# A change to a kernel

A Trainium2 kernel in raw Bass. Each change is traced through the code before it is run; then its result is given, and at the end why.

## The inputs

The reference program's inputs, by name, type and shape:

~~~text
x: float32 [16, 256, 128]
ctx_1024: float32 [16, 64, 128]
fside_BxSxS2_0: float32 [16, 256, 64]
mask_BxS2_ik0: int32 [16, 64]
mask_1x1xSxS2_ik0: int32 [1, 1, 256, 64]
mask_SxS2_bk1: bool [256, 64]
mask_BxS2_bf0: bool [16, 64]
g_xattn: float32 [4]
g_ffn: float32 [4]
L0_xattn_Wq_w: float32 [128, 128]
L0_xattn_Wq_b: float32 [128]
L0_xattn_Wk_w: float32 [128, 128]
L0_xattn_Wk_b: float32 [128]
L0_xattn_Wv_w: float32 [128, 128]
L0_xattn_Wv_b: float32 [128]
L0_xattn_Wo_w: float32 [128, 128]
L0_xattn_Wo_b: float32 [128]
L0_ffn_gate_w: float32 [8, 128]
L0_ffn_W1: float32 [8, 128, 512]
L0_ffn_b1: float32 [8, 512]
L0_ffn_W2: float32 [8, 512, 128]
L0_ffn_b2: float32 [8, 128]
L0_ffn_sW1: float32 [128, 512]
L0_ffn_sb1: float32 [512]
L0_ffn_sW2: float32 [512, 128]
L0_ffn_sb2: float32 [128]
L1_xattn_w_q: float32 [128, 128]
L1_xattn_b_q: float32 [128]
L1_xattn_w_k: float32 [128, 128]
L1_xattn_b_k: float32 [128]
L1_xattn_w_v: float32 [128, 128]
L1_xattn_b_v: float32 [128]
L1_xattn_w_o: float32 [128, 128]
L1_xattn_b_o: float32 [128]
L1_ffn_weight: float32 [128, 128]
L2_xattn_Wq: float32 [128, 128]
L2_xattn_bq: float32 [128]
L2_xattn_Wk: float32 [128, 128]
L2_xattn_bk: float32 [128]
L2_xattn_Wv: float32 [128, 128]
L2_xattn_bv: float32 [128]
L2_xattn_Wo: float32 [128, 128]
L2_xattn_bo: float32 [128]
L2_ffn_w_gate: float32 [128, 16]
L2_ffn_w_noise: float32 [128, 16]
L2_ffn_W1: float32 [16, 128, 256]
L2_ffn_b1: float32 [16, 256]
L2_ffn_W2: float32 [16, 256, 128]
L2_ffn_b2: float32 [16, 128]
L3_xattn_Wq: float32 [128, 128]
L3_xattn_bq: float32 [128]
L3_xattn_Wk: float32 [128, 128]
L3_xattn_bk: float32 [128]
L3_xattn_Wv: float32 [128, 128]
L3_xattn_bv: float32 [128]
L3_xattn_Wo: float32 [128, 128]
L3_xattn_bo: float32 [128]
L3_ffn_switch_w: float32 [128, 8]
L3_ffn_switch_b: float32 [8]
L3_ffn_w1: float32 [8, 128, 512]
L3_ffn_b1: float32 [8, 512]
L3_ffn_w2: float32 [8, 512, 128]
L3_ffn_b2: float32 [8, 128]
~~~

## The kernel

This version passes the check below. Parts that the changes do not touch are left out, as marked.

~~~python
from contextlib import ExitStack
import numpy as np
import concourse.bass as bass
from concourse import mybir
ALU = mybir.AluOpType
ACT = mybir.ActivationFunctionType
AXX = mybir.AxisListType.X
AXXY = mybir.AxisListType.XY
F32 = mybir.dt.float32
I32 = mybir.dt.int32
U32 = mybir.dt.uint32
U8 = mybir.dt.uint8
P = 128
B, S, SK, D = 16, 256, 64, 128
NH, DK = 16, 8
NT = B * S // P
CH = 4
NC = NT // CH
CT = CH * P
QT = S // P
GH = 4
NG = NH // GH
NP = NH // 2
LAYERS = 4
E0, F0 = 8, 512
CHOICES = (2, 1)
HT = NT // 2
HALF = tuple(-(-(c * HT + E0 - 1) // (2 * CH)) * 2 * CH for c in CHOICES)
GROUPS = tuple(2 * tiles // CH for tiles in HALF)
ROWS = max(HALF) * P
E2, F2 = 4, 256
EPS = 1e-5
NEG = -float(2 ** 100)
LAST = 8
class Count:
    def __init__(self, sem, base):
        self.sem, self.base = sem, base
# ... lines 38 to 48 stand in the diff
        self.up, self.act = up, act
# ... lines 50 to 56 stand in the diff
def build(nc, ins, out, sorted_x, sorted_y):
    ctx = ExitStack()
    with ctx:
        def sb(name, shape, dt=F32):
            return ctx.enter_context(nc.sbuf_tensor(name, shape, dt))
        def pb(name, shape=(P, 512)):
            return ctx.enter_context(nc.psum_tensor(name, list(shape), F32))
        def sem(name):
            return ctx.enter_context(nc.semaphore(name))
        x = sb("x", [P, NT, D])
        xnT = sb("xnT", [P, NT * P])
        ctxT = sb("ctxT", [P, (B + 1) * SK])
        ident = sb("ident", [P, P])
        hmask = sb("hmask", [P, GH, SK])
        wat = sb("wat", [P, LAYERS, 4, D])
        bqk = sb("bqk", [P, LAYERS, 2])
        bvh = sb("bvh", [P, LAYERS, D])
        bo = sb("bo", [1, LAYERS, D])
        ones1 = sb("ones1", [1, P])
        tg = sb("tg", [P, 2 * LAYERS])
        bias1 = sb("bias1", [P, B, QT, SK])
        bias2 = sb("bias2", [P, QT, SK])
        bias3 = sb("bias3", [P, B, QT, SK])
        mk1 = sb("mk1", [P, B, SK], I32)
        mk2 = sb("mk2", [P, QT, SK], I32)
        mk3 = sb("mk3", [P, QT, SK], U8)
        kp3 = sb("kp3", [P, B, SK], U8)
        pen3 = sb("pen3", [P, QT, SK])
# ... lines 85 to 88 left out
        gw = sb("gw", [P, 2, E0])
        swb = sb("swb", [P, E0])
        w21 = sb("w21", [P, E2, F2])
        w22 = sb("w22", [P, E2, F2 // P, D])
        b21 = sb("b21", [P, E2, F2 // P])
        b22 = sb("b22", [P, E2, D])
        b2c = sb("b2c", [P, D])
        gc2 = sb("gc2", [P, E2])
        wq4 = sb("wq4", [P, D])
        wab = sb("wab", [P, 4])
        wtn = sb("wtn", [P, 2, D])
        mmean = sb("mmean", [P, P])
        st = sb("st", [P, NT, 6])
        mean = sb("mean", [P, NT])
        vr = sb("vr", [P, 4, NT])
        xn = sb("xn", [P, 2, CH, D])
        xrows = sb("xrows", [P, NT, D])
        czero = sb("czero", [P, 2, 3, SK])
        qTs = sb("qTs", [P, 2, S])
        kblk = sb("kblk", [P, 2, GH, SK])
        vblk = sb("vblk", [P, 2, NP, 4 * DK])
        sbs = sb("sbs", [P, 2, NH * SK])
# ... lines 111 to 117 stand in the diff
        xs = sbs[:, 0, :].rearrange("p (s n) -> p s n", s=2)
        hT = sp[:].rearrange("p j n -> p (j n)").rearrange("p (s f n) -> p s f n", s=2, f=F0 // P)
        wcopy = sp[:].rearrange("p j (w f n) -> p j w f n", w=2, f=F0 // P)
        b1copy = sb("b1copy", [P, CH, F0 // P])
        b2copy = sb("b2copy", [P, 2, CH, D])
        xg = sbs[:, 0, :].rearrange("p (s n) -> p s n", s=2)
        xgT = sbs[:, 1, :].rearrange("p (s n) -> p s n", s=2)
        hs = pT[:, 0].rearrange("p a q -> p (a q)").rearrange("p (s f n) -> p s f n", s=2, f=F0 // P)
        yb = pT[:, 1].rearrange("p a q -> p (a q)").rearrange("p (s n) -> p s n", s=2)
        pen1, pkp = (xrows[:, k * NT // 4:(k + 1) * NT // 4, :].rearrange("p t d -> p (t d)").rearrange("p (b k) -> p b k", b=B) for k in range(2))
        fetched = xrows
        xstage = sb("xstage", [P, 2, CH, D])
        tri = sb("tri", [P, P])
        onesm = sb("onesm", [P, P])
        zeros = sb("zeros", [P, CT])
        pTf = pT[:].rearrange("p s a q -> p (s a q)")
        rt = pTf[:, 0:5 * NT * E0].rearrange("p (k t e) -> p k t e", k=5, t=NT)
        upto = pTf[:, 5 * NT * E0:8 * NT * E0].rearrange("p (k h t e) -> p k h t e", k=2, h=2, e=E0)
        tsum = sb("tsum", [P, 2, 2, E0 // 2 + E0])
        first_row = sb("first_row", [P, NT])
        tile_no = sb("tile_no", [1, max(GROUPS) * CH])
        ended = b2copy[0:1].rearrange("p s t d -> p (s t d)")[:, 0:max(GROUPS) * CH * E0].rearrange("p (n e) -> p n e", e=E0)
# ... lines 140 to 148 left out
        psM = pb("psM")
        psO = pb("psO", (P, 2, 512))
        ld = {n: sem("ld_" + n) for n in "x ctx const attw mask ffn0 ffn1 ffn2 ffn3 gate zero".split()}
# ... lines 152 to 155 left out
        router = dict(zip((1, 7), stages("router", dict(xs=NC, kept=NC), 2)))
        LN = [Stage(**ln[n], **router.get(n, {})) for n in range(2 * LAYERS)]
        att = stages("att", ATT_STEPS, LAYERS)
        added = [{}] + stages("att", KEYS_STEPS, LAYERS - 1)
        AT = [Stage(**att[l], **added[l]) for l in range(LAYERS)]
        FF = [Stage(**stages(f"ffn{n}", dict.fromkeys(names.split(), 0), 1)[0])
# ... lines 162 to 179 left out
        block = ctx.enter_context(nc.Block())
        def x_done(n):
            l, ffn = divmod(n, 2)
            if not ffn:
                return AT[l].x(NT)
            return FF[l].x({0: 2 * NC, 1: NC, 2: NC * (E2 + 1), 3: NC}[l])
        def tile_of(b, qt):
            return b * QT + qt
# ... lines 188 to 211 left out
        def _(sp_):
            sp_.dma_start(x[:], ins["x"].rearrange("(t p) d -> p t d", p=P)).then_inc(ld["x"], 16)
            sp_.dma_start(ctxT[:, 0:B * SK], ins["ctxT"]).then_inc(ld["ctx"], 16)
            sp_.dma_start(ident[:], ins["ident"]).then_inc(ld["const"], 16)
            sp_.dma_start(hmask[:], ins["hmask"]).then_inc(ld["const"], 16)
            sp_.dma_start(iota8[:], ins["iota8"].partition_broadcast(P)).then_inc(ld["const"], 16)
            for l in range(LAYERS):
                sp_.dma_start(wat[:, l], ins["wat"][l].rearrange("w i o -> i w o")).then_inc(ld["attw"], 16)
            sp_.dma_start(bqk[:], ins["bqk"]).then_inc(ld["attw"], 16)
            sp_.wait_ge(s_setup, 2)
            for h in range(2):
                sp_.dma_start(bvh[64 * h:64 * h + 64, :, h * D // 2:(h + 1) * D // 2],
                              ins["bv"][:, h].partition_broadcast(P // 2)).then_inc(ld["attw"], 16)
            sp_.dma_start(bo[:], ins["bo"].partition_broadcast(1)).then_inc(ld["attw"], 16)
# ... lines 226 to 269 left out
        def ln_vector(dve, n):
            q = LN[n]
            if n == 0:
                dve.wait_ge(ld["x"], 16)
                with dve.Fori(0, NC) as c:
                    statistics(0, c * CH, CH)
            else:
                s, v = x_done(n - 1)
                dve.wait_ge(s, v)
            dve.wait_ge(s_stat, (n + 1) * NT)
            even, odd = st[:, :, 0:3], st[:, :, 3:6]
            v, y, a, b_ = (vr[:, k] for k in range(4))
            done = [RN_STEPS * n]
            def step(op):
                done[0] += 1
                op.then_inc(s_rn, 1)
                dve.wait_ge(s_rn, done[0])
            step(nc.vector.tensor_tensor(b_, even[:, :, 1], odd[:, :, 1], ALU.subtract))
            step(nc.vector.tensor_tensor(b_, b_, b_, ALU.mult))
            step(nc.vector.tensor_tensor(v, even[:, :, 2], odd[:, :, 2], ALU.add))
            step(nc.vector.scalar_tensor_tensor(v, b_, D / 4.0, v, ALU.mult, ALU.add))
            step(nc.vector.tensor_scalar(v, v, 1.0 / D, EPS, ALU.mult, ALU.add))
            step(nc.vector.tensor_tensor(mean[:], even[:, :, 1], odd[:, :, 1], ALU.add))
            step(nc.vector.tensor_scalar(mean[:], mean[:], 0.5, None, ALU.mult))
            dve.wait_ge(*q.std(1))
            step(nc.vector.reciprocal(y, a))
            step(nc.vector.tensor_tensor(b_, y, y, ALU.mult))
            step(nc.vector.tensor_tensor(b_, b_, v, ALU.mult))
            step(nc.vector.tensor_scalar(b_, b_, -0.5, 1.5, ALU.mult, ALU.add))
            step(nc.vector.tensor_tensor(y, y, b_, ALU.mult))
            step(nc.vector.scalar_tensor_tensor(a, mean[:], -1.0, y, ALU.mult, ALU.mult))
            def chunk(c, s, first):
                if not first:
                    dve.wait_ge(*q.xt(c - 1))
                    if n in (1, 7):
                        dve.wait_ge(*q.kept(c - 1))
                for t in range(CH - 1):
                    op = nc.vector.tensor_scalar(xn[:, s, t, :], x[:, bass.ds(c * CH + t, 1), :], mean[:, bass.ds(c * CH + t, 1)],
                                                 y[:, bass.ds(c * CH + t, 1)], ALU.subtract, ALU.mult)
                op.then_inc(q.xn.sem, 1)
            for s in range(2):
                chunk(s, s, True)
            with dve.Fori(1, NC // 2) as i:
                for s in range(2):
                    chunk(i * 2 + s, s, False)
        def ln_scalar(act, n, router, after_first=None):
            q = LN[n]
            act.wait_ge(s_rn, RN_STEPS * n + 5)
            nc.scalar.activation(vr[:, 2], vr[:, 0], ACT.Sqrt).then_inc(q.std.sem, 1)
            def normalise(c, s, first):
                if not first:
                    act.wait_ge(*q.xt(c - 1))
                    if router is not None:
                        act.wait_ge(*q.kept(c - 1))
                tile = c * CH + CH - 1
                nc.scalar.activation(xn[:, s, CH - 1, :], x[:, bass.ds(tile, 1), :].rearrange("p a d -> p (a d)"), ACT.Identity,
                                     bias=vr[:, 2, bass.ds(tile, 1)], scale=vr[:, 1, bass.ds(tile, 1)]).then_inc(q.xa.sem, 1)
            def evac(c, s, first):
                act.wait_ge(*q.xt(c + 1))
                ps = psO[:, s, :]
                nc.scalar.activation(xnT[:, bass.ds(c * CT, CT)], ps, ACT.Copy).then_inc(q.xnT.sem, 1)
                if router is not None:
                    if not first:
                        act.wait_ge(s_lg[router], c - 1)
                    nc.scalar.activation(xs[:, s, :], ps, ACT.Copy).then_inc(q.xs.sem, 1)
# ... lines 335 to 348 left out
        def ln_tensor(pe, n, router, after_first=None, before_last=None):
            q = LN[n]
            def logits(c, s):
                pe.wait_ge(*q.xs(c + 1))
                for t in range(CH):
                    mm = nc.tensor.matmul(psM[:, bass.ds((c * CH + t) * E0, E0)], xs[:, s, t * P:(t + 1) * P],
                                          gw[:, router, :], start=True, stop=True)
                mm.then_inc(s_lg[router], 1)
            def chunk(c, s, first):
                pe.wait_ge(*q.xn(c + 1))
                pe.wait_ge(*q.xa(c + 1))
                if not first:
                    pe.wait_ge(*(q.xnT if router is None else q.xs)(c - 1))
                ps = psO[:, s, :]
                for t in range(CH):
                    mm = nc.tensor.transpose(ps[:, t * P:(t + 1) * P], xn[:, s, t, :], ident[:])
                mm.then_inc(q.xt.sem, 1)
# ... lines 366 to 378 left out
        def units(eng, unit, tail):
            for k in range(2 * QT):
                unit(k, k // QT, k // QT, k % QT, k)
            with eng.Fori(1, B // 2 - 1) as i:
                for j in range(2 * QT):
                    unit(i * (2 * QT) + j, i * 2 + j // QT, j // QT, j % QT, None)
            for k in range(NT - 2 * QT, NT + tail):
                unit(k, k // QT, k // QT % 2, k % QT, k)
        def known(k, low, high=NT + 2):
            return k is None or low <= k < high
        def att_tensor(pe, l):
            q = AT[l]
            sdone = q.sub if l == 0 else q.added
            def queries(b):
                nc.tensor.matmul(psM[:, 0:S], wat[:, l, 0, :], xnT[:, bass.ds(b * S, S)], start=True, stop=True).then_inc(q.qp.sem, 1)
            def keys_values(b, s):
                pe.wait_ge(*q.ctx(b + 1))
                nc.tensor.matmul(psM[:, S:S + SK], wat[:, l, 1, :], czero[:, s, 1, :], start=True, stop=True)
                for h in range(2):
                    at = S + SK + h * D // 2
                    mm = nc.tensor.matmul(psM[:, at:at + D // 2], czero[:, s, 1 - h:3 - h, :].rearrange("p a k -> p (a k)"),
                                          wat[:, l, 2, h * D // 2:(h + 1) * D // 2], start=True, stop=True)
                mm.then_inc(q.kv.sem, 1)
            def scores(b, s, first):
                pe.wait_ge(*q.qT(b + 1))
                pe.wait_ge(*q.kblk(b + 1))
                if not first:
                    pe.wait_ge(*sdone(2 * b))
                for g in range(NG):
                    r = slice(32 * g, 32 * g + 32)
                    for qt in range(QT):
                        mm = nc.tensor.matmul(psS[:, g, qt * 256:qt * 256 + 256], qTs[r, s, qt * P:(qt + 1) * P],
                                              kblk[r, s, :, :].rearrange("p h k -> p (h k)"), start=True, stop=True)
                mm.then_inc(q.scores.sem, 1)
            def transpose_rows(u, j, h, first):
                if not first:
                    pe.wait_ge(*q.pT(2 * u + h))
                for i in range(4):
                    p = 4 * h + i
                    mm = nc.tensor.transpose(psT[:, i * P:(i + 1) * P], sp[:, j, p * P:(p + 1) * P], ident[:])
                mm.then_inc(q.t.sem, 1)
            def times_values(u, s, qt, h):
                pe.wait_ge(*q.pT(2 * u + h + 1))
                for g in (2 * h, 2 * h + 1):
                    for pp in range(2):
                        a = 2 * g + pp
                        mm = nc.tensor.matmul(psO[32 * g:32 * g + 32, qt, 0:P], vblk[:, s, a, :], pT[:, qt, a, :],
                                              start=(pp == 0), stop=(pp == 1), tile_position=(0, 32 * g))
                if h:
                    mm.then_inc(q.o.sem, 1)
            def unit(u, b, s, qt, k):
                j = 2 * s + qt
                last_s = s if qt else 1 - s
                if known(k, 0, NT):
                    pe.wait_ge(*q.prob(u + 1))
                    transpose_rows(u, j, 0, k == 0)
# ... lines 435 to 440 stand in the diff
                    if known(k, 3):
                        pe.wait_ge(*q.x(u - 2))
                    pe.wait_ge(*q.vblk(b + qt))
                    times_values(u - 1, last_s, 1 - qt, 0)
                if known(k, 0, NT):
                    transpose_rows(u, j, 1, False)
                if known(k, 1, NT + 1):
                    times_values(u - 1, last_s, 1 - qt, 1)
                if known(k, 2):
                    pe.wait_ge(*q.attnT(u - 1))
                    nc.tensor.matmul(psO[:, qt, 256:256 + D], attnT[:, qt, :], wat[:, l, 3, :], start=True, stop=False)
                    nc.tensor.matmul(psO[:, qt, 256:256 + D], ones1[:, :], bo[:, l, :], start=False, stop=True).then_inc(q.y.sem, 1)
                if qt == 0 and known(k, 0, NT - 2 * QT):
                    scores(b + 2, s, False)
# ... lines 455 to 460 stand in the diff
            pe.wait_ge(s_vz, 1)
            if l == 0:
                pe.wait_ge(ld["attw"], 8 * 16)
            if l == 1:
# ... lines 465 to 470 stand in the diff
            scores(1, 1, False)
            units(pe, unit, 2)
        def att_scalar(act, l):
            q = AT[l]
            def evac_queries(b, s):
                act.wait_ge(*q.qp(b + 1))
# ... lines 477 to 483 stand in the diff
            def exp_rows(u, j):
                act.wait_ge(*q.sub(u + 1))
                nc.scalar.activation(sp[:, j, :], sp[:, j, :], ACT.Exp).then_inc(q.esc.sem, 1)
            def evac_rows(u, qt, h):
                act.wait_ge(*q.t(2 * u + h + 1))
                nc.scalar.activation(pT[:, qt, 4 * h:4 * h + 4, :].rearrange("p a q -> p (a q)"), psT[:, :], ACT.Copy).then_inc(q.pT.sem, 1)
            def unit(u, b, s, qt, k):
                if known(k, 2):
                    act.wait_ge(*q.o(u - 1))
                evac_rows(u, qt, 0)
                if qt == 0 and known(k, 0, NT - 2 * QT):
                    evac_queries(b + 2, s)
                    evac_keys_values(b + 2, s, False)
                evac_rows(u, qt, 1)
                if known(k, 0, NT - 3):
                    exp_rows(u + 3, (2 * s + qt + 3) % 4)
            if l == 0:
                act.wait_ge(ld["attw"], 8 * 16)
            def first_queries():
                for b in range(2):
                    evac_queries(b, b)
            for b in range(2):
                evac_keys_values(b, b, True)
            ln_scalar(act, 2 * l, None, first_queries)
            exp_rows(0, 0)
            exp_rows(1, 1)
            exp_rows(2, 2)
# ... lines 511 to 516 stand in the diff
                dve.wait_ge(*q.scores(b + 1))
                if l == 0:
                    nc.vector.tensor_reduce(mx[:, j, :], src.rearrange("p g (h k) -> p k g h", h=GH), AXXY, ALU.max).then_inc(q.mx.sem, 1)
                    dve.wait_ge(*q.mx(u + 1))
                    if not early:
                        dve.wait_ge(*q.t(2 * u - 6))
                    nc.vector.tensor_tensor(sp[:, j, :].rearrange("p (g h k) -> p g h k", g=NG, h=GH),
                                            src.rearrange("p g (h k) -> p g h k", h=GH),
                                            mx[:, j, :].rearrange("p (a c k) -> p a c k", a=1, c=1).broadcast_to([P, NG, GH, SK]),
                                            ALU.subtract).then_inc(q.sub.sem, 1)
                else:
                    if not first:
                        dve.wait_ge(*q.sub(u - 1))
                    bias = bias2[:, qt, :] if l == 2 else (bias1 if l == 1 else bias3)[:, bass.ds(b, 1), qt, :]
                    bias = bias.rearrange("p k -> p () () k") if l == 2 else bias.rearrange("p b k -> p b () k")
                    nc.vector.tensor_tensor(sbs[:, qt, :].rearrange("p (g h k) -> p g h k", g=NG, h=GH),
                                            src.rearrange("p g (h k) -> p g h k", h=GH),
                                            bias.broadcast_to([P, NG, GH, SK]), ALU.add).then_inc(q.added.sem, 1)
                    dve.wait_ge(*q.added(u + 1))
                    nc.vector.tensor_reduce(mx[:, j, 0:NH], sbs[:, qt, :].rearrange("p (h k) -> p h k", k=SK), AXX, ALU.max).then_inc(q.mx.sem, 1)
            def sum_rows(u, j, early):
                dve.wait_ge(*q.esc(u + 1))
                if not early:
                    dve.wait_ge(*q.prob(u - 1))
                n = SK if l == 0 else NH
                rd = rden[:, j % 2, 0:n]
                rows = sp[:, j, :].rearrange("p (h k) -> p k h" if l == 0 else "p (h k) -> p h k", k=SK)
                nc.vector.tensor_reduce(rd, rows, AXX, ALU.add).then_inc(q.esum.sem, 1)
                dve.wait_ge(*q.esum(u + 1))
                nc.vector.reciprocal(rd, rd).then_inc(q.erec.sem, 1)
            def output(u, qt):
                dve.wait_ge(*q.o(u + 1))
                nc.vector.tensor_copy(attnT[:, qt, :], psO[:, qt, 0:P]).then_inc(q.attnT.sem, 1)
            def residual(u, qt):
                dve.wait_ge(*q.y(u + 1))
                xt = x[:, bass.ds(u, 1), :].rearrange("p a d -> p (a d)")
# ... lines 553 to 558 stand in the diff
                    output(u - 1, 1 - qt)
                if known(k, 2):
                    residual(u - 2, qt)
                if known(k, 0, NT - 2):
                    sum_rows(u + 2, (j + 2) % 4, not known(k, 0))
# ... lines 564 to 569 stand in the diff
                dve.wait_ge(s_pen, 8)
            for v in range(3):
                score_rows(v, v // QT, v, v < 2, True)
                if v:
                    sum_rows(v - 1, v - 1, True)
            units(dve, unit, 2)
        def att_gpsimd(pool, l):
            q = AT[l]
            def context(b, s, early):
# ... lines 579 to 590 stand in the diff
                    pool.wait_ge(*q.o(2 * b - 2))
                for pp in range(2):
                    op = nc.gpsimd.tensor_tensor(
                        vblk[:, s, :, :].rearrange("k (g e) c -> k g e c", e=2)[:, :, pp, 2 * DK * pp:2 * DK * (pp + 1)].rearrange("k g (h d) -> k g h d", h=2),
                        vraw[:, s, :].rearrange("k (h g e d) -> k g h e d", h=2, g=NG, e=2)[:, :, :, pp, :],
                        bvh[:, l, :].rearrange("k (h g e d) -> k g h e d", h=2, g=NG, e=2)[:, :, :, pp, :], ALU.add)
                op.then_inc(q.vblk.sem, 1)
            def shift(u, j, early):
                qt = j % 2
                pool.wait_ge(*q.mx(u + 1))
                if not early:
                    pool.wait_ge(*q.t(2 * u - 6))
                nc.gpsimd.tensor_tensor(sp[:, j, :].rearrange("p (h k) -> p h k", k=SK), sbs[:, qt, :].rearrange("p (h k) -> p h k", k=SK),
                                        mx[:, j, 0:NH].rearrange("p (h k) -> p h k", k=1).broadcast_to([P, NH, SK]),
                                        ALU.subtract).then_inc(q.sub.sem, 1)
            def scale(u, j):
                buf = sp[:, j, :].rearrange("p (h k) -> p h k", k=SK)
                if l == 0:
                    rd = rden[:, j % 2, :].rearrange("p (a k) -> p a k", a=1)
                else:
                    rd = rden[:, j % 2, 0:NH].rearrange("p (h k) -> p h k", k=1)
                pool.wait_ge(*q.erec(u + 1))
# ... lines 613 to 620 stand in the diff
                    if known(k, 0, NT - 2 * QT):
                        context(b + 3, 1 - s, False)
                    if known(k, 0, NT - QT):
                        values(b + 1, 1 - s, not known(k, 2))
                if known(k, 0, NT - 2):
# ... lines 626 to 633 stand in the diff
                if l:
                    shift(v, v, True)
                if v:
                    scale(v - 1, v - 1)
            units(pool, unit, 0)
        def route_vector(dve, r):
            done = [0]
            def step(op):
                done[0] += 1
                op.then_inc(s_rt[r], 1)
                dve.wait_ge(s_rt[r], done[0])
            lg = psM[:, 0:NT * E0].rearrange("p (t e) -> p t e", e=E0)
            pr, oh1, oh2, tmp, cnt = (rt[:, k] for k in range(5))
            m, sm, m1, m2, idx = (rs[:, k] for k in range(5))
            choices = [oh1, oh2][:CHOICES[r]]
            def over(v):
                return v.rearrange("p (t e) -> p t e", e=1).broadcast_to([P, NT, E0])
            iota = iota8[:, :].rearrange("p (t e) -> p t e", t=1).broadcast_to([P, NT, E0])
            def one_hot(dst, src, top):
                step(nc.vector.tensor_reduce(top, src, AXX, ALU.max))
                step(nc.vector.tensor_tensor(tmp, src, over(top), ALU.is_equal))
                step(nc.vector.tensor_tensor(cnt, tmp, iota, ALU.mult))
# ... lines 656 to 660 left out
            else:
                step(nc.vector.tensor_tensor(pr, lg, swb[:, :].rearrange("p (t e) -> p t e", t=1).broadcast_to([P, NT, E0]), ALU.add))
# ... lines 663 to 665 left out
            step(nc.vector.tensor_reduce(sm, pr, AXX, ALU.add))
            step(nc.vector.reciprocal(sm, sm))
            step(nc.vector.tensor_tensor(pr, pr, over(sm), ALU.mult))
            one_hot(oh1, pr, m1)
            if r == 0:
                step(nc.vector.tensor_tensor(tmp, pr, oh1, ALU.mult))
# ... lines 672 to 674 left out
                step(nc.vector.tensor_tensor(cnt, oh1, oh2, ALU.add))
# ... lines 676 to 685 left out
            for d in (1, 2, 4, 8):
                step(nc.vector.tensor_tensor(upto[:, 1 - src, :, h:], upto[:, src, :, h:], upto[:, src, :, h - d:h + HT - d], ALU.add))
# ... lines 688 to 690 left out
            step(nc.vector.tensor_tensor(many, total.rearrange("p h e -> p h e ()").broadcast_to([P, 2, E0, HT]),
                                         first_row[:, 0:HT].rearrange("p (a c k) -> p a c k", a=1, c=1).broadcast_to([P, 2, E0, HT]), ALU.is_gt))
            step(nc.vector.tensor_reduce(tsum[:, 0, :, g:], many, AXX, ALU.add))
            st_ = 0
            for d in (1, 2, 4):
                step(nc.vector.tensor_tensor(tsum[:, 1 - st_, :, g:], tsum[:, st_, :, g:], tsum[:, st_, :, g - d:g + E0 - d], ALU.add))
                st_ = 1 - st_
            cnt4 = cnt.rearrange("p (h t) e -> p h t e", h=2)
            step(nc.vector.tensor_tensor(cnt4, ps[:, 0], upto[:, src, :, h - 1:h + HT - 1], ALU.add))
            for half in range(2):
                step(nc.vector.scalar_tensor_tensor(cnt4[:, half], tsum[:, st_, half, g - 1:g + E0 - 1].rearrange("p e -> p () e").broadcast_to([P, HT, E0]),
                                                    float(P), cnt4[:, half], ALU.mult, ALU.add))
            for k, oh in enumerate(choices):
                step(nc.vector.tensor_tensor(tmp, cnt, oh, ALU.mult))
                step(nc.vector.tensor_reduce(idx, tmp, AXX, ALU.add))
                step(nc.vector.tensor_copy(rows[:, 0:NT * CHOICES[r]].rearrange("p (t c) -> p t c", c=CHOICES[r])[:, :, k], idx))
            rows_at = done[0]
            step(nc.vector.tensor_scalar(tsum[:, st_, 1, g:], tsum[:, st_, 1, g:], float(HALF[r]), None, ALU.add))
            n = GROUPS[r] * CH
            step(nc.vector.tensor_tensor(ended[:, 0:n, :].rearrange("p (h n) e -> p h n e", h=2),
                                         tile_no[:, 0:n].rearrange("p (h n e) -> p h n e", h=2, e=1).broadcast_to([1, 2, n // 2, E0]),
                                         tsum[0:1, st_, :, g:].rearrange("p h e -> p h () e").broadcast_to([1, 2, n // 2, E0]), ALU.is_ge))
            step(nc.vector.tensor_reduce(expf[:, 0:n], ended[:, 0:n, :], AXX, ALU.add))
# ... lines 714 to 716 left out
            if r == 0:
                step(nc.vector.tensor_tensor(sm, m1, m2, ALU.add))
                step(nc.vector.reciprocal(sm, sm))
                step(nc.vector.tensor_scalar(sm, sm, tgc, None, ALU.mult))
                step(nc.vector.tensor_tensor(pw[:, 0], m1, sm, ALU.mult))
                step(nc.vector.tensor_tensor(pw[:, 1], m2, sm, ALU.mult))
            else:
                step(nc.vector.tensor_scalar(pw[:, 0], m1, tgc, None, ALU.mult))
# ... lines 725 to 735 left out
        def shared_tensor(pe):
            q, nf = FF[0], F0 // P
            pe.wait_ge(*LN[1].xnT(NC))
            pe.wait_ge(ld["ffn0"], (2 * (E0 + 1) + 1) * 16)
            def up(c, first):
                for f in range(nf):
                    if not first:
                        pe.wait_ge(*q.dact((c - 1) * nf + f + 1))
                    nc.tensor.matmul(psS[:, f, :], w1[:, E0, f * P:(f + 1) * P], xnT[:, bass.ds(c * CT, CT)], start=True, stop=True).then_inc(q.dup.sem, 1)
# ... lines 745 to 766 left out
        def shared_scalar(act):
            q, nf = FF[0], F0 // P
            def chunk(c, s, first):
                for f in range(nf):
# ... lines 771 to 773 left out
                    nc.scalar.activation(hT[:, s, f, :], psS[:, f, :], ACT.Gelu, bias=b1[:, 0, E0, f:f + 1]).then_inc(q.dact.sem, 1)
# ... lines 775 to 779 left out
        def shared_vector(dve):
            q = FF[0]
            with dve.Fori(0, NC // 2) as i:
                for s in range(2):
                    c = i * 2 + s
                    dve.wait_ge(*q.dy(c + 1))
                    xt = x[:, bass.ds(c * CH, CH), :].rearrange("p a d -> p (a d)")
                    nc.vector.scalar_tensor_tensor(xt, psO[:, s, :], tg[:, LAYERS:LAYERS + 1], xt, ALU.mult, ALU.add).then_inc(q.x.sem, 1)
# ... lines 788 to 795 left out
        def moe_tensor(pe, r):
# ... lines 797 to 834 left out
            if r:
                pe.wait_ge(*LN[7].xnT(NC))
# ... lines 837 to 841 left out
        def moe_scalar(act, r):
# ... lines 843 to 849 left out
            def gelu(j, t, first):
# ... lines 851 to 853 left out
                for f in range(nf):
                    op = nc.scalar.activation(hs[:, t % 2, f, :], psS[:, t % 2, f * P:(f + 1) * P], func, bias=b1copy[:, t, f:f + 1])
# ... lines 856 to 863 left out
        def moe_vector(dve, r):
# ... lines 865 to 874 left out
            def outputs(g, s, k, first):
# ... lines 876 to 879 left out
                nc.vector.tensor_tensor(yb[:, s, :], psO[:, s, :], b2copy[:, s].rearrange("p t d -> p (t d)"), ALU.add).then_inc(q.ye.sem, 1)
            def group(g, s, k, first, last):
                for t in range(CH):
                    if t == 0:
                        copy_weights(g * CH + 3, s, 3, first and s == 0)
                    elif not last:
# ... lines 886 to 889 left out
            def combine(h, cc):
                c = h * (NC // 2) + cc
                dve.wait_ge(s_ga[r][cc % 2], (h * (NC // 4) + cc // 2 + 1) * nch * CH * 16)
                for n in range(nch):
                    if n:
                        dve.wait_ge(*q.ix(c + 1))
                    for t in range(CH):
                        xt = x[:, bass.ds(c * CH + t, 1), :].rearrange("p a d -> p (a d)")
                        y = fetched[:, (cc * CH + t) * nch + n, :] if nch == 2 else fetched[:, bass.ds(c * CH + t, 1), :].rearrange("p a d -> p (a d)")
                        op = nc.vector.scalar_tensor_tensor(xt, y, pw[:, n, bass.ds(c * CH + t, 1)], xt, ALU.mult, ALU.add)
# ... lines 900 to 914 left out
        def penalties(pool):
            pool.wait_ge(ld["mask"], 5 * 16)
            nc.gpsimd.tensor_scalar(pen1, mk1[:], 0.0, NEG, ALU.is_equal, ALU.mult).then_inc(s_pen, 1)
            nc.gpsimd.tensor_scalar(bias2[:], mk2[:], 0.0, NEG, ALU.is_equal, ALU.mult).then_inc(s_pen, 1)
            nc.gpsimd.tensor_scalar(pen3[:], mk3[:], NEG, None, ALU.mult).then_inc(s_pen, 1)
            nc.gpsimd.tensor_scalar(pkp, kp3[:], NEG, None, ALU.mult).then_inc(s_pen, 1)
            pool.wait_ge(s_pen, 4)
            for qt in range(QT):
                nc.gpsimd.tensor_tensor(bias1[:, :, qt, :], bias1[:, :, qt, :], pen1, ALU.add).then_inc(s_pen, 1)
                nc.gpsimd.tensor_tensor(bias3[:, :, qt, :], pkp, pen3[:, qt, :].rearrange("p (a k) -> p a k", a=1).broadcast_to([P, B, SK]),
                                        ALU.add).then_inc(s_pen, 1)
            pool.wait_ge(s_pen, 8)
        def moe_gpsimd(pool, r):
            q, nch = LN[1 if r == 0 else 7], CHOICES[r]
            nt = CH * nch
            def keep(c, s, first):
                pool.wait_ge(*q.xn(c + 1))
                pool.wait_ge(*q.xa(c + 1))
                nc.gpsimd.tensor_copy(xrows[:, bass.ds(c * CH, CH), :], xn[:, s]).then_inc(q.kept.sem, 1)
# ... lines 934 to 956 left out
            pool.wait_ge(*q.kept(NC))
# ... lines 958 to 978 left out
        def tern_prepare_vector(dve):
            dve.wait_ge(ld["ffn1"], 16)
            nc.vector.tensor_reduce(wab[:, 0:1], wq4[:], AXX, ALU.add, apply_absolute_value=True).then_inc(s_tw, 1)
            dve.wait_ge(s_ws, 1)
            nc.vector.tensor_scalar(wab[:, 1:2], psM[:, 0:1], EPS, None, ALU.max).then_inc(s_tw, 1)
# ... lines 984 to 986 left out
            nc.vector.tensor_scalar(wtn[:, 0], wq4[:], wab[:, 2:3], None, ALU.mult).then_inc(s_tw, 1)
# ... lines 988 to 993 left out
            nc.vector.tensor_scalar(wq4[:], wtn[:, 0], wab[:, 1:2], None, ALU.mult).then_inc(s_tw, 1)
        def tern_tensor(pe):
            q = FF[1]
            pe.wait_ge(*LN[3].xnT(NC))
            pe.wait_ge(s_tw, 8)
            def chunk(c, s, first):
                if not first:
                    pe.wait_ge(*q.act(c - 1))
                nc.tensor.matmul(psS[:, s, :], wq4[:], xnT[:, bass.ds(c * CT, CT)], start=True, stop=True).then_inc(q.up.sem, 1)
# ... lines 1003 to 1025 left out
        def tern_vector(dve):
            q = FF[1]
            with dve.Fori(0, NC // 2) as i:
                for s in range(2):
                    c = i * 2 + s
                    dve.wait_ge(*q.y(c + 1))
                    xt = x[:, bass.ds(c * CH, CH), :].rearrange("p a d -> p (a d)")
                    nc.vector.scalar_tensor_tensor(xt, psO[:, s, :], tg[:, LAYERS + 1:LAYERS + 2], xt, ALU.mult, ALU.add).then_inc(q.x.sem, 1)
                    dve.wait_ge(*q.x(c + 1))
                    statistics(4, c * CH, CH)
        def four_prepare_vector(dve):
# ... lines 1037 to 1039 left out
            nc.vector.tensor_scalar(gc2[:, :], tg[:, LAYERS + 2:LAYERS + 3].broadcast_to([P, E2]), low * top, None, ALU.mult).then_inc(s_setup, 1)
            dve.wait_ge(s_setup, 3)
            nc.vector.tensor_scalar(gc2[:, 1:2], tg[:, LAYERS + 2:LAYERS + 3], top, None, ALU.mult).then_inc(s_setup, 1)
            dve.wait_ge(s_setup, 4)
            nc.vector.tensor_scalar(b2c[:], b22[:, 0, :], gc2[:, 0:1], None, ALU.mult).then_inc(s_setup, 1)
            for e in range(1, E2):
                dve.wait_ge(s_setup, 4 + e)
                nc.vector.scalar_tensor_tensor(b2c[:], b22[:, e, :], gc2[:, e:e + 1], b2c[:], ALU.mult, ALU.add).then_inc(s_setup, 1)
        def four_tensor(pe):
            q, ne, nf = FF[2], E2, F2 // P
            pe.wait_ge(*LN[5].xnT(NC))
            pe.wait_ge(ld["ffn2"], (2 * E2 + 2) * 16)
            def up(c, e, first_chunk):
                for f in range(nf):
# ... lines 1054 to 1056 left out
                    nc.tensor.matmul(psS[:, k % 4, :], w21[:, e, f * P:(f + 1) * P], xnT[:, bass.ds(c * CT, CT)], start=True, stop=True).then_inc(q.up.sem, 1)
# ... lines 1058 to 1075 left out
        def four_scalar(act):
            q, ne, nf = FF[2], E2, F2 // P
            def chunk(c, first):
                for e in range(ne):
                    for f in range(nf):
# ... lines 1081 to 1083 left out
                        nc.scalar.activation(hT[:, e % 2, f, :], psS[:, (e * nf + f) % 4, :], ACT.Relu, bias=b21[:, e, f:f + 1]).then_inc(q.act.sem, 1)
# ... lines 1085 to 1087 left out
        def four_vector(dve):
            q, ne = FF[2], E2
            with dve.Fori(0, NC) as c:
                for e in range(ne):
# ... lines 1092 to 1094 left out
                    xt = x[:, bass.ds(c * CH, CH), :].rearrange("p a d -> p (a d)")
                    nc.vector.scalar_tensor_tensor(xt, psO[:, e % 2, :], gc2[:, e:e + 1], xt, ALU.mult, ALU.add).then_inc(q.x.sem, 1)
                dve.wait_ge(*q.x(c * (ne + 1) + ne))
                xc = x[:, bass.ds(c * CH, CH), :]
                nc.vector.tensor_tensor(xc, xc, b2c[:, :].rearrange("p (a d) -> p a d", a=1).broadcast_to([P, CH, D]), ALU.add).then_inc(q.x.sem, 1)
# ... lines 1100 to 1102 left out
        def _(pe):
            pe.wait_ge(ld["const"], 9 * 16)
            pe.wait_ge(s_setup, 1)
            for n in range(LAST):
                l, ffn = divmod(n, 2)
                if ffn:
                    ln_tensor(pe, n, {1: 0, 7: 1}.get(n))
                else:
                    att_tensor(pe, l)
                    continue
                if l in (0, 3):
                    rank_tensor(pe, l // 3)
                    if l == 0:
                        shared_tensor(pe)
                        pe.wait_ge(s_tw, 1)
                        nc.tensor.matmul(psM[:, 0:1], mmean[:, :], wab[:, 0:1], start=True, stop=True).then_inc(s_ws, 1)
                    moe_tensor(pe, l // 3)
                elif l == 1:
# ... lines 1121 to 1124 left out
        def _(act):
# ... lines 1126 to 1128 left out
            for n in range(LAST):
                l, ffn = divmod(n, 2)
                if ffn:
                    ln_scalar(act, n, {1: 0, 7: 1}.get(n))
                else:
                    att_scalar(act, l)
                    continue
                if l in (0, 3):
                    route_scalar(act, l // 3)
                    if l == 0:
                        shared_scalar(act)
                    moe_scalar(act, l // 3)
                elif l == 1:
                    tern_scalar(act)
                else:
                    four_scalar(act)
        @block.vector
        def _(dve):
            nc.vector.memset(ones1[:], 1.0)
            nc.vector.memset(mmean[:], 1.0 / (D * D)).then_inc(s_setup, 1)
            nc.vector.memset(bvh[:], 0.0)
            nc.vector.memset(czero[:], 0.0)
            nc.vector.memset(zeros[:], 0.0)
            nc.vector.memset(onesm[:], 1.0)
            nc.vector.memset(vblk[:], 0.0).then_inc(s_setup, 1)
            nc.vector.memset(ctxT[:, B * SK:(B + 1) * SK], 0.0).then_inc(s_vz, 1)
            dve.wait_ge(s_tg, 1)
# ... lines 1156 to 1165 stand in the diff
                        tern_prepare_vector(dve)
                        four_prepare_vector(dve)
                    moe_vector(dve, l // 3)
                elif l == 1:
                    tern_vector(dve)
                else:
                    four_vector(dve)
        @block.gpsimd
        def _(pool):
            pool.wait_ge(ld["ctx"], 16)
            pool.wait_ge(ld["const"], 9 * 16)
            pool.wait_ge(ld["attw"], 8 * 16)
            pool.wait_ge(s_vz, 1)
            for n in range(LAST):
                l, ffn = divmod(n, 2)
                if not ffn:
                    att_gpsimd(pool, l)
                elif l in (0, 3):
                    moe_gpsimd(pool, l // 3)
def kernel(**inputs):
    import concourse.bacc as bacc
    from concourse.bass_utils import run_bass_kernel_spmd
# ... lines 1188 to 1194 left out
    head = np.arange(P) // DK % GH
    data = {
        "x": a["x"].reshape(B * S, D),
        "ctxT": T(a["ctx_1024"].reshape(B * SK, D)),
        "ident": np.eye(P, dtype=np.float32),
        "hmask": np.repeat((head[:, None] == np.arange(GH)).astype(np.float32)[:, :, None] / np.float32(np.sqrt(DK)), SK, 2).astype(np.float32),
        "iota8": (np.arange(E0) - E0).astype(np.float32),
        "wat": np.stack([np.stack([by_half(T(a[w.format(n)])) if n == "v" else T(a[w.format(n)]) for n in "qkvo"]) for w, _ in att]),
        "bqk": np.ascontiguousarray(np.stack([np.stack([a[b.format(n)] for n in "qk"]) for _, b in att]).transpose(2, 0, 1)),
# ... lines 1204 to 1220 left out
        "mk2": a["mask_1x1xSxS2_ik0"].reshape(S, SK),
# ... lines 1222 to 1232 left out
    out = nc.dram_tensor("out_dram", (B * S, D), F32, kind="ExternalOutput").ap()
# ... lines 1234 to 1236 left out
    return r.results[0]["out_dram"].reshape(B, S, D)
~~~

## The check

Each version is built for the chip and then run in the instruction-level simulator with its race detector on. The run must end, and the outputs must be finite and agree with the reference within bounds. A version can fail by a data race, a semaphore race, a deadlock, NaN or inf, wrong values, a read of memory that it has not written, or a refusal by the build. The simulator fills memory that was never written with NaN and refuses most reads of bytes that still belong to an earlier tile.

## Change 1, to the kernel above

~~~diff
--- before.py
+++ after.py
@@ -38,11 +38,11 @@
     def __call__(self, value):
         return self.sem, self.base + value
 class Stage:
-    def __init__(self, std=None, xn=None, xt=None, xnT=None, xs=None, kept=None, xa=None, ctx=None, kraw=None, vraw=None, kv=None, qp=None, qT=None, kblk=None, vblk=None, scores=None, mx=None, sub=None,
+    def __init__(self, std=None, xn=None, xt=None, xnT=None, xs=None, kept=None, xa=None, ctx=None, vraw=None, kv=None, qp=None, qT=None, kblk=None, vblk=None, scores=None, mx=None, sub=None,
                  t=None, pT=None, o=None, attnT=None, y=None, x=None, esc=None, esum=None, erec=None, prob=None,
                  added=None, up=None, act=None, dup=None, dact=None, dy=None, copied=None, xgt=None, xgT=None, ye=None, ix=None):
         self.std, self.xn, self.xt, self.xnT, self.xs, self.kept, self.xa = std, xn, xt, xnT, xs, kept, xa
-        self.ctx, self.kraw, self.vraw, self.kv, self.qp, self.qT, self.kblk, self.vblk = ctx, kraw, vraw, kv, qp, qT, kblk, vblk
+        self.ctx, self.vraw, self.kv, self.qp, self.qT, self.kblk, self.vblk = ctx, vraw, kv, qp, qT, kblk, vblk
         self.scores, self.mx, self.sub, self.t, self.pT, self.o = scores, mx, sub, t, pT, o
         self.esc, self.esum, self.erec, self.prob, self.added = esc, esum, erec, prob, added
         self.attnT, self.y, self.x = attnT, y, x
@@ -50,7 +50,7 @@
         self.dup, self.dact, self.dy, self.copied, self.xgt, self.xgT, self.ye, self.ix = dup, dact, dy, copied, xgt, xgT, ye, ix
 RN_STEPS = 13
 LN_STEPS = dict(std=1, xn=NC, xa=NC, xt=NC, xnT=NC)
-ATT_STEPS = dict(ctx=B + 1, kraw=B, vraw=B, kv=B, qp=B, qT=B, kblk=B, vblk=B, scores=B, mx=NT, sub=NT, esc=NT, esum=NT, erec=NT, prob=NT,
+ATT_STEPS = dict(ctx=B + 1, vraw=B, kv=B, qp=B, qT=B, kblk=B, vblk=B, scores=B, mx=NT, sub=NT, esc=NT, esum=NT, erec=NT, prob=NT,
                  t=2 * NT, pT=2 * NT, o=NT, attnT=NT, y=NT, x=NT)
 KEYS_STEPS = dict(added=NT)
 FFN_NAMES = "up act y x dup dact dy copied xgt xgT ye ix"
@@ -111,7 +111,6 @@
         sp = sb("sp", [P, 4, NH * SK])
         pT = sb("pT", [P, 2, NP, P])
         mx = sb("mx", [P, 4, SK])
-        kraw = sb("kraw", [P, 2, SK])
         vraw = sb("vraw", [P, 2, D])
         rden = sb("rden", [P, 2, SK])
         attnT = sb("attnT", [P, 2, P])
@@ -435,6 +434,7 @@
                 if qt == 0 and known(k, 0, NT - 2 * QT):
                     pe.wait_ge(*q.vraw(b + 2))
                     pe.wait_ge(*q.qT(b + 2))
+                    pe.wait_ge(*q.kblk(b + 2))
                     keys_values(b + 2, s)
                     queries(b + 2)
                 if known(k, 1, NT + 1):
@@ -455,6 +455,7 @@
             def first_queries():
                 pe.wait_ge(*LN[2 * l].xnT(1))
                 pe.wait_ge(*q.vraw(2))
+                pe.wait_ge(*q.kblk(2))
                 queries(0)
                 pe.wait_ge(*q.qT(1))
                 queries(1)
@@ -465,6 +466,7 @@
                 pe.wait_ge(s_tw, 2)
             keys_values(0, 0)
             pe.wait_ge(*q.vraw(1))
+            pe.wait_ge(*q.kblk(1))
             keys_values(1, 1)
             ln_tensor(pe, 2 * l, None, first_queries, lambda: scores(0, 0, True))
             pe.wait_ge(*LN[2 * l].xnT(NC))
@@ -477,7 +479,6 @@
                 nc.scalar.activation(qTs[:, s, :], psM[:, 0:S], ACT.Identity, bias=bqk[:, l, 0:1]).then_inc(q.qT.sem, 1)
             def evac_keys_values(b, s, first):
                 act.wait_ge(*q.kv(b + 1))
-                nc.scalar.activation(kraw[:, s, :], psM[:, S:S + SK], ACT.Identity, bias=bqk[:, l, 1:2]).then_inc(q.kraw.sem, 1)
                 if not first:
                     act.wait_ge(*q.vblk(b - 1))
                 nc.scalar.activation(vraw[:, s, :], psM[:, S + SK:S + SK + D], ACT.Copy).then_inc(q.vraw.sem, 1)
@@ -511,6 +512,9 @@
             units(act, unit, 0)
         def att_vector(dve, l):
             q = AT[l]
+            def keys(b, s):
+                nc.vector.scalar_tensor_tensor(kblk[:, s, :, :], psM[:, S:S + SK].rearrange("p (a k) -> p a k", a=1).broadcast_to([P, GH, SK]),
+                                               bqk[:, l, 1:2], hmask[:, :, :], ALU.add, ALU.mult).then_inc(q.kblk.sem, 1)
             def score_rows(u, b, j, first, early):
                 qt = j % 2
                 src = psS[:, :, qt * 256:(qt + 1) * 256]
@@ -553,6 +557,10 @@
                 nc.vector.scalar_tensor_tensor(xt, psO[:, qt, 256:256 + D], tg[:, l:l + 1], xt, ALU.mult, ALU.add).then_inc(q.x.sem, 1)
             def unit(u, b, s, qt, k):
                 j = 2 * s + qt
+                if qt == 0 and known(k, 0, NT - 2 * QT):
+                    dve.wait_ge(*q.qp(b + 3))
+                    dve.wait_ge(*q.scores(b + 1))
+                    keys(b + 2, s)
                 if known(k, 0, NT - 3):
                     score_rows(u + 3, b + 1 + qt, (j + 3) % 4, False, not known(k, 1))
                 if known(k, 1, NT + 1):
@@ -564,6 +572,12 @@
                 if known(k, 2):
                     dve.wait_ge(*q.x(u - 1))
                     statistics(2 * l + 1, u - 2, 1)
+            if l == 0:
+                dve.wait_ge(ld["attw"], 8 * 16)
+            for b in range(2):
+                dve.wait_ge(*q.kv(b + 1))
+                keys(b, b)
+            ln_vector(dve, 2 * l)
             if l == 0:
                 dve.wait_ge(s_tg, 1)
             if l == 1:
@@ -579,12 +593,6 @@
                 if not early:
                     pool.wait_ge(*q.kv(b - 1))
                 nc.gpsimd.tensor_copy(czero[:, s, 1, :], ctxT[:, bass.ds(b * SK, SK)]).then_inc(q.ctx.sem, 1)
-            def keys(b, s, early):
-                pool.wait_ge(*q.kraw(b + 1))
-                if not early:
-                    pool.wait_ge(*q.scores(b - 1))
-                nc.gpsimd.tensor_tensor(kblk[:, s, :, :], kraw[:, s, :].rearrange("p (a k) -> p a k", a=1).broadcast_to([P, GH, SK]),
-                                        hmask[:, :, :], ALU.mult).then_inc(q.kblk.sem, 1)
             def values(b, s, early):
                 pool.wait_ge(*q.vraw(b + 1))
                 if not early:
@@ -613,8 +621,6 @@
                 nc.gpsimd.tensor_tensor(buf, buf, rd.broadcast_to([P, NH, SK]), ALU.mult).then_inc(q.prob.sem, 1)
             def unit(u, b, s, qt, k):
                 j = 2 * s + qt
-                if qt == 0 and known(k, 0, NT - 2 * QT):
-                    keys(b + 2, s, False)
                 if l and known(k, 0, NT - 3):
                     shift(u + 3, (j + 3) % 4, not known(k, 1))
                 if qt == 1:
@@ -626,8 +632,6 @@
                     scale(u + 2, (j + 2) % 4)
             for b in range(2):
                 context(b, b, True)
-            for b in range(2):
-                keys(b, b, True)
             values(0, 0, True)
             context(2, 0, False)
             for v in range(3):
@@ -1156,10 +1160,12 @@
             dve.wait_ge(ld["const"], 9 * 16)
             for n in range(LAST):
                 l, ffn = divmod(n, 2)
-                ln_vector(dve, n)
-                if not ffn:
+                if ffn:
+                    ln_vector(dve, n)
+                else:
                     att_vector(dve, l)
-                elif l in (0, 3):
+                    continue
+                if l in (0, 3):
                     route_vector(dve, l // 3)
                     if l == 0:
                         shared_vector(dve)
~~~

### Trace

1. Hunks in diff order.
 - `Stage` and `ATT_STEPS` lose `kraw`. The buffer `kraw` [P, 2, SK] goes.
 - PE gains `pe.wait_ge(*q.kblk(b + 2))` before `keys_values(b + 2, s)`, `kblk(2)` in `first_queries`, and `kblk(1)` before `keys_values(1, 1)`.
 - ACT loses the evacuation of psM[:, S:S+SK] into `kraw`.
 - DVE gains `keys`, one `scalar_tensor_tensor` from psM into `kblk`. It is called in `unit` behind `qp(b + 3)` and `scores(b + 1)`, and twice in a prologue before `ln_vector`, which moves into `att_vector`.
 - Pool loses `keys` and its calls.
 - The DVE main loop calls `ln_vector` itself only for odd n.

2. Operands of `keys`. in0 is psM[:, 256:320] broadcast to [128, 4, 64], the scalar is `bqk[:, l, 1:2]`, in1 is `hmask`, and the output is `kblk[:, s]`. There is one PSUM tensor input, and VectorE may take one. All tensors are fp32 on 128 partitions starting at 0. The old route computed (k + bias) on ACT and then multiplied by `hmask`; `ALU.add, ALU.mult` gives the same value in the same order. `hmask` is covered by `dve.wait_ge(ld["const"], 9 * 16)`. For `bqk`, the `attw` DMAs are 4 for `wat`, 1 for `bqk`, 2 for `bvh` and 1 for `bo`, so `8 * 16` is the full count. Two of them wait for `s_setup` 2, which DVE's own memsets raise earlier, so this wait cannot block itself.

3. Prologue by hand. Pool copies `context(0)` and `context(1)`. PE runs `keys_values(0, 0)`, giving kv=1. DVE passes `kv(1)`, writes kblk[:, 0] and gives kblk=1; ACT writes vraw[:, 0]. PE waits `vraw(1)` and `kblk(1)`, then overwrites psM in `keys_values(1, 1)`, giving kv=2. DVE gives kblk=2 and enters `ln_vector`. PE's `first_queries` waits `vraw(2)` and `kblk(2)` before `queries(0)` touches the same bank. Every PE write into psM is thus behind both readers.

4. Does moving `ln_vector` behind the keys make a cycle? Besides the `attw` loads at l=0, PE's `keys_values(0, 0)` needs `ctx`, `s_vz` and, at l=1, `s_tw` 2. DVE raised those in the initial memsets or in `tern_prepare_vector`. ACT runs both `evac_keys_values` before `ln_scalar`, and PE runs both products before `ln_tensor`, so all engines agree on the order. At l≥1 the previous layer's x updates precede `att_vector` on DVE. No cycle arises.

5. Steady state, u=0, b=0. DVE waits qp=3. PE's unit 0 needs `prob(1)`: `sum_rows(0)` runs in the DVE prologue and `scale(0)` in the Pool prologue. PE then needs vraw=2, qT=2 and kblk=2, all from the prologue, and ctx=3 from `context(2, 0, False)`. It issues `keys_values(2)` and `queries(2)`, so qp=3. DVE then needs scores=1, already waited for, and gives kblk=3. PE's `scores(2, 0)` at the end of the unit waits `kblk(3)`, now met.

6. A middle trip, u=10, b=5. DVE waits qp=8.
 - PE must first finish unit 9. Its `attnT(8)` comes from `output(7)` in DVE unit 8, and its `x(7)` from `residual(6)`, also DVE unit 8.
 - PE unit 8 ends with `scores(6)`, needing kblk=7 from `keys(6)` in DVE unit 8 and `added(12)` (`sub` at l=0) from `score_rows(11)` there.
 - PE unit 10 needs `prob(11)`, whose `sum_rows(10)` ran in DVE unit 8.
 - The pT count that the first transpose needs comes from ACT unit 9, which waits only `o(8)` before evacuating.
 Nothing PE needs lies behind the blocked DVE instruction.

7. Last trip: `known(k, 0, NT - 2 * QT)` admits k<28, so b reaches 13, with `qp(16)` and `keys(15)`. That totals kblk=16=B and qp=16. Units 28 and later have no keys on DVE or products on PE. The counts agree.

8. Reuse of `kblk`. `keys(b + 2, s)` overwrites slot s last read by `scores(b)`, whose completion is scores=b+1, the value waited for. At a new layer, DVE has already passed `scores(16)` in the layer before. PE's read waits `kblk(b + 1)`. All increments of `kblk` now come from DVE alone, so there is no mixing of sources.

9. Waits that left with Pool's `keys`: `kraw` and `scores(b-1)`. Remaining Pool accesses have their own guards. `values` waits `vraw` and, after the first uses, `o`. `context` waits `kv(b - 1)`. `shift` waits `mx` and `t`. `values(0, 0, True)` in a later layer waits `vraw(1)`, which follows kv=1 on PE, behind all earlier PE matmuls; the Trainium skill says matmuls complete in program order. That closes the reuse of `vblk`.

10. Is psM safe between engines? `keys(b + 2)` waits qp rather than kv, so it starts only after PE's `queries` write into the same bank, and the next PE write waits for `kblk`. PE against DVE is closed. ACT against DVE is not: after qp=b+3 ACT's `evac_queries` and `evac_keys_values` read psM while DVE reads psM[:, 256:320]. In the prologue both start at kv=1. No printed semaphore orders the two reads. They do not write, so no value depends on their order.

11. The Trainium skill's PSUM page says two engines on one bank and quadrant at once collide on the chip, reads against reads included. [P, 512] fp32 is one 2 KiB bank, so this is a real hazard on silicon. Whether the check's bank-conflict test counts two reads is not settled by the code. As a memory race between a read and a write, the pair does not qualify.

12. Weighing. Counts, slot reuse, operands and progress all close. The riskiest new access is DVE's psM read: against PE it is closed by `pe.wait_ge(*q.kblk(b + 2))` and `dve.wait_ge(*q.qp(b + 3))`; against ACT it is only read beside read. The forecast is a pass, with a bank conflict between those two reads as the one alternative.

Verdict before the run: it passes the check (chance of passing: 66 in 100).

### Result

The version failed with a data race.

~~~text
PsumBankConflict: PSUM bank conflict (core 0): Activation READ(psM) and the earlier DVE READ(psM) both use PSUM bank 5, partitions 0-31, and nothing orders them: the earlier instruction is DVE instruction #9 and engine Activation is only synchronized with DVE instructions through #8.
Prior Instruction I-6399 : DVE TensorScalarPtr wait:S[att_kv]>=1 out=[dt.float32@kblk_set:[[512, 128], [1, 256]]] in=[dt.float32@psM_set+256:[[512, 128], [0, 4], [1, 64]], dt.float32@bqk_set+1:[[8, 128], [1, 1]], dt.float32@hmask_set:[[256, 128], [1, 256]]] op0=AluOpType.add reverse0=False op1=AluOpType.mult reverse1=False apply_transpose=False is_tensor_scalar_addr=False is_scalar_tensor_tensor=True is_tensor_tensor_scan=False negate_second_output=False  update:S[att_kblk]++1
Current Instruction I-4291 : ACT Activation wait:S[att_kv]>=1 out=[dt.float32@vraw_set:[[256, 128], [1, 128]]] in=[dt.float32@psM_set+320:[[512, 128], [1, 128]], 0, 1, 0] func=ActivationFunctionType.Copy  update:S[att_vraw]++1
~~~

## Trying a fix

Steps 10 and 11 found it. In the prologue the DVE read `psM_set+256` and the Activation read `psM_set+320` both wait `att_kv` 1 and share PSUM bank 5. The repair must order every pair: a `vraw` wait inside `keys` serves the prologue, and in `unit` also covers the earlier `evac_queries` read.

~~~diff
--- before.py
+++ after.py
@@ -514,4 +514,5 @@
             q = AT[l]
             def keys(b, s):
+                dve.wait_ge(*q.vraw(b + 1))
                 nc.vector.scalar_tensor_tensor(kblk[:, s, :, :], psM[:, S:S + SK].rearrange("p (a k) -> p a k", a=1).broadcast_to([P, GH, SK]),
                                                bqk[:, l, 1:2], hmask[:, :, :], ALU.add, ALU.mult).then_inc(q.kblk.sem, 1)
~~~

DVE now reads psM after ACT's `vraw` copy; the next ACT read follows a PE write that waits for `kblk`. The new risk is a cycle. In unit 2b, ACT's copy for b+2 needs `vblk(b + 1)`, made by Pool in unit 2b-1, whose `mx` and `o` need no DVE work beyond unit 2b-1. In the prologue ACT copies without a `vblk` wait. Counts stay unchanged; a hidden second fault is the remaining risk. Chance of passing: 88 in 100.

The patched version passed the check.

The run confirms that the `vraw` wait in `keys` orders both engines' `psM` reads and adds no deadlock; the patched version was not run on a chip. This cures the fault. DVE's key build gives up its overlap with ACT's copy and, in units, also trails Pool's `vblk`. The forecast's "made by Pool in unit 2b-1" fails for b=0: `values(0, 0, True)` runs in Pool's prologue.

## Why change 1 failed

The rule comes from the message and agrees with the Trainium skill's PSUM page: ScalarE and VectorE reads of one bank and quadrant need an order between them, disjoint columns included.

Before the change ACT evacuated both the keys, into `kraw`, and the values, so one queue made these reads.

A chip is exposed too: the page reports `PSUM_COLLISION`, status 1004 and wrong data for overlapping ScalarE and VectorE reads. This kernel was not run on one.

The trace in hindsight. Step 11 stopped short. It cited the rule "reads against reads included", then said that whether the check counts two reads "is not settled by the code". The skill page makes read against read an error, so step 10's unordered pair was reason enough to forecast a failure. Step 10's "They do not write, so no value depends on their order" is also false of a chip: the page says colliding readers mostly get wrong data. Step 12 repeated this as "only read beside read" and so forecast a pass, which was wrong.

Step 10 did place the first meeting correctly: "In the prologue both start at kv=1". Its unit pair, `evac_queries` and the values read after `qp(b + 3)`, was real by the code, though the message shows only the prologue. In the patched version the wait inside `keys` covers both places.

Step 2's count of the `attw` DMAs holds: 4 + 1 + 2 + 1 is 8. Its "Two of them wait for `s_setup` 2" is one short, since the `bo` DMA is issued behind the same wait. Step 4's "DVE raised those" is false of `ctx`, which Pool's `context` raises. Step 6's "which waits only `o(8)` before evacuating" leaves out the `t` waits inside `evac_rows`, which PE's own transposes raise. None of these slips bears on the failure.

To carry over. When a change moves one of several evacuations of a PSUM bank to another engine, check that the two engines' accesses to each bank and quadrant are ordered by a semaphore, even when both only read and their columns are disjoint.
